# A change to a kernel

A Trainium2 kernel in raw Bass. Each change is traced through the code before it is run; then its result is given, and at the end why.

## The inputs

From the reference program:

~~~python
kernel_name = 'mk_conv_preact_d4_conv_nchw16_156f0f'
~~~

The reference program's inputs, by name, type and shape:

~~~text
x: float32 [64, 16, 128, 128]
L1_conv_weight_int8: float32 [16, 16, 3, 3]
L1_conv_scale_weight: float32 [16]
L1_conv_bias: float32 [16]
L2_conv_filter_w: float32 [16, 16, 5]
L3_conv_weight: float32 [16, 16, 3, 3]
~~~

## The kernel

This version passes the check below. Parts that the changes do not touch are left out, as marked.

~~~python
import concourse.bass as bass
from concourse import mybir
from contextlib import ExitStack
H = 128
C = 16
G = 8
CPG = C // G
RB = 8
NJ = H // RB
PW = H + 4
L = 2
EPS = 1e-5
TINY = 1e-30
MAGIC = 1.5 * 2.0 ** 23
QMAX = 127.0
XUP = 2.0 ** 8
WUP = 2.0 ** 14
SLOTS = 4
B_RING = 6
BPI = H * NJ // 512
HALO2 = [(-2, -2, 0), (-1, -1, 0), (-1, -2, 1), (RB, 1, RB - 1), (RB, 2, RB - 2), (RB + 1, 2, RB - 1)]
def conv_net(nc, x, ident, gmat, gsel, w1, w1h, w2, w2h, w3, w3h, scale_w, bias, x1d, out):
    f32 = mybir.dt.float32
    bf16 = mybir.dt.bfloat16
    f16 = mybir.dt.float16
    ALU = mybir.AluOpType
    ACT = mybir.ActivationFunctionType
    AX = mybir.AxisListType
    B = x.shape[0]
    def need(eng, sem, value):
        if not isinstance(value, int) or value > 0:
            eng.wait_ge(sem, value)
    def stand(eng, sem, value, also, count):
        eng.wait_ge(also, count)
        need(eng, sem, value)
    class Link:
        def __init__(self, eng, sem, base):
            self.eng, self.sem, self.at = eng, sem, base
        def done(self, ins):
            self.at = self.at + 1
            ins.then_inc(self.sem, 1)
            return ins
        def wait(self):
            self.eng.wait_ge(self.sem, self.at)
    def by_row(t, e):
        return t.rearrange("p (q e m) -> p e q m", e=2, m=C)[:, e, :, :]
    def images(step, first, last, turn):
        for i in range(first, last):
            step(i, i // turn, i % turn)
    keep = ExitStack()
    with keep:
        def persistent(name, shape, dt=f32):
            return keep.enter_context(nc.sbuf_tensor(name, shape, dt))
        def sem(name):
            return keep.enter_context(nc.semaphore(name))
# ... lines 56 to 70 left out
        banks = [keep.enter_context(nc.psum_tensor(f"bank{n}", [H, 512], f32)) for n in range(8)]
        FLAT = (NJ + 2) * PW
        taps = (None, 3, 5, 3)
        SK = RB - 1
        SFLAT = FLAT + 2 * RB
        kinds = (None, bf16, f16, f16)
        parts = (None, 1, 2, 2)
        mats = (None, 3, 2, 3)
        outer = (None, 6 * C, H, 6 * C)
        wt = [None] + [persistent(f"wt{l}", [H, parts[l], mats[l], H], kinds[l]) for l in (1, 2, 3)]
        wth = [None] + [persistent(f"wth{l}", [H, 2, 2, H] if l == 2 else [6 * C, parts[l], H], kinds[l])
                        for l in (1, 2, 3)]
        wf = [None] + [persistent(f"wf{l}", [H, taps[l], H]) for l in (1, 2, 3)]
        whf = [None] + [persistent(f"whf{l}", [outer[l], H]) for l in (1, 2, 3)]
        wsum = persistent("wsum", [H, H])
        wtop = [None, None] + [{k: persistent(f"w{k}{l}", [n, 1]) for k, n in (("p", H), ("1", 1), ("s", H), ("i", H), ("u", H))}
                               for l in (2, 3)]
        xn = [None] + [[persistent(f"xn{l}_{n}", [H, parts[l], FLAT], kinds[l]) for n in range(2)] for l in (1, 2, 3)]
        x1s = [persistent(f"X{n}", [H, C, H]) for n in range(2)]
        x1_in = [sem(f"x1_in{n}") for n in range(2)]
        const_loaded = sem("const_loaded")
        w_loaded = sem("w_loaded")
        W_PIECES = 3 + 2 + len(HALO2)
        w_top = sem("w_top")
        w_top_t = sem("w_top_t")
        unscale_ready = sem("unscale_ready")
        w_top_all = sem("w_top_all")
        w_chain = sem("w_chain")
        w_high = sem("w_high")
        w_split = sem("w_split")
        pads_zeroed = sem("pads_zeroed")
        ones_set = sem("ones_set")
        mem = ExitStack()
        with mem:
            def sb(name, shape, dt=f32):
                return mem.enter_context(nc.sbuf_tensor(name, shape, dt))
            X = x1s + [sb(f"X{n}", [H, C, H]) for n in range(2, SLOTS)]
            W = sb("W", [H, C, H])
            W16 = sb("W16", [H, 2, C, H], f16)
            YX = [sb(f"YX{n}", [H, C, 2 * H]) for n in range(2)]
# ... lines 111 to 113 left out
            S = sb("S", [H, C, H])
            AD = sb("AD", [H, G, CPG * H])
# ... lines 116 to 186 left out
            PADS = [(l, n) for l in (1, 2, 3) for n in range(2)]
            NORM = 4
            QUADS = C // 4
            A_FIRST, A_LAST = 1, 3
# ... lines 191 to 196 left out
            def known(i):
                return not isinstance(i, int) or 0 <= i < B
            with nc.Block() as block:
                @block.sync
                def _(sp):
                    def load(n, h, slot):
                        stand(sp, x1_stored[slot], 16 * h, const_loaded, 16 * 5)
                        stand(sp, reached, n - 3, const_loaded, 16 * 5)
                        sp.dma_start(X[slot][:, :, :], x[n, :, :, :]).then_inc(x_loaded[slot], 16)
                    def step(i, h, slot, last=False):
                        if not last:
                            load(i + 3, h + (slot + 3) // SLOTS, (slot + 3) % SLOTS)
                        stand(sp, out_ps, QUADS * (i + 1), const_loaded, 16 * 5)
                        sp.dma_start(x1d[i, :, :, 0:H].rearrange("j (r c) w -> (j r) c w", c=C),
                                     X[slot][:, :, :]).then_inc(x1_stored[slot], 16)
                    sp.dma_start(X[0][:, :, :], x[0, :, :, :]).then_inc(x_loaded[0], 16)
                    for t, s in ((idt, ident), (gm, gmat), (gs, gsel), (swt, scale_w), (bst, bias)):
                        sp.dma_start(t[:, :], s).then_inc(const_loaded, 16)
                    load(1, 0, 1)
                    load(2, 0, 2)
                    for l, body in ((1, w1), (2, w2), (3, w3)):
                        sp.dma_start(wf[l][:, :, :], body).then_inc(w_loaded, 16)
                    for l, rows in ((1, w1h), (3, w3h)):
                        sp.dma_start(whf[l][:, :], rows).then_inc(w_loaded, 16)
                    sp.wait_ge(ones_set, 4)
                    for k, (row, _, o) in enumerate(HALO2):
                        r = row % RB
                        sp.dma_start(whf[2][C * r:C * r + C, C * o:C * o + C],
                                     w2h[C * k:C * k + C, C * o:C * o + C]).then_inc(w_loaded, 16)
                    for i in range(A_FIRST):
                        step(i, i // SLOTS, i % SLOTS)
                    images(step, A_FIRST, B - A_LAST, SLOTS)
                    for i in range(B - A_LAST, B):
                        step(i, i // SLOTS, i % SLOTS, last=i + 3 >= B)
                    for n in range(SLOTS):
                        sp.wait_ge(x1_stored[n], 16 * (B // SLOTS))
                        if n < 2:
                            sp.wait_ge(reached, B - SLOTS + n + 1)
                            sp.dma_start(x1s[n][:, :, :],
                                         x1d[n, :, :, 0:H].rearrange("j p w -> p j w")).then_inc(x1_in[n], 16)
                @block.gpsimd
                def _(pool):
                    nc.gpsimd.memset(ones[:, :], 1.0).then_inc(ones_set, 1)
                    nc.gpsimd.memset(onesm[:, :], 1.0 / (2 * H)).then_inc(ones_set, 1)
                    nc.gpsimd.memset(onesv[:, :], 1.0 / (CPG * H * H)).then_inc(ones_set, 1)
                    nc.gpsimd.memset(whf[2][:, :], 0.0).then_inc(ones_set, 1)
                    nc.gpsimd.memset(wt[2][:, :, :, :], 0.0).then_inc(ones_set, 1)
                    nc.gpsimd.memset(wth[2][:, :, :, :], 0.0).then_inc(ones_set, 1)
                    def zero_pads(k):
                        l, n = PADS[k]
                        nc.gpsimd.memset(xn[l][n][:, :, :], 0.0).then_inc(pads_zeroed, 1)
                    def squares(k, n):
                        mean = m0[:, :] if k == 0 else mean1[:, n, :]
# ... lines 250 to 313 left out
                    def step(i, h, slot):
                        odd = slot % 2
                        prep, post, ahead = known(i + 1), known(i - 1), known(i + 2)
                        for q in range(QUADS):
                            sum12(i, q)
                        if post:
                            squares(1, i - 1)
                        for q in range(QUADS):
                            sum123(i, q)
                        for q in range(QUADS):
                            one_u6(i, q)
                        if ahead:
                            squares(0, i + 2)
                        if post:
                            add_eps(1, i - 1)
                        if prep:
                            first_e(i + 1, 1 - odd, 0)
                        if ahead:
                            add_eps(0, i + 2)
                        if post:
                            deviation(1, i - 1)
                        if prep:
                            first_e(i + 1, 1 - odd, 1)
                        if ahead:
                            deviation(0, i + 2)
                        if prep:
                            first_e(i + 1, 1 - odd, 2)
                            first_e(i + 1, 1 - odd, 3)
                        if ahead:
                            for q in range(QUADS):
                                lower_w(i + 2, q)
                        if 4 <= i < 4 + len(PADS):
                            zero_pads(i - 4)
# ... lines 347 to 367 left out
                def _(act):
# ... lines 369 to 392 left out
                    def copy_out(i, q, into, ps, sb, free=None):
# ... lines 394 to 396 left out
                        nc.scalar.activation(into[:, 4 * q:4 * q + 4, :],
                                             banks[q][:, :].rearrange("p (m w) -> p m w", m=4),
                                             ACT.Copy).then_inc(sb, 1)
                    def transposed(n, odd, q):
                        act.wait_ge(t_ps, 4 * n + q + 1)
                        nc.scalar.activation(YX[odd][:, 4 * q:4 * q + 4, H:2 * H],
                                             banks[4 + q % 2][:, :].rearrange("p (m w) -> p m w", m=4),
                                             ACT.Copy).then_inc(t_used, 1)
                    def upper_weights(l):
                        if l == 1:
                            act.wait_ge(w_loaded, 16 * W_PIECES)
                        else:
                            act.wait_ge(w_chain, (7, 13)[l - 2])
                        if l == 2:
                            act.wait_ge(ones_set, 6)
                            for to, of in ((wt[2], wsum), (wth[2], whf[2])):
                                for e in range(2):
                                    ins = nc.scalar.activation(by_row(to[:, 0, e, :], e), by_row(of[:, :], e), ACT.Copy)
                                ins.then_inc(w_high, 1)
                        else:
                            nc.scalar.activation(wt[l][:, 0, :, :], wf[l][:, :, :], ACT.Copy).then_inc(w_high, 1)
                            nc.scalar.activation(wth[l][:, 0, :], whf[l][:, :], ACT.Copy).then_inc(w_high, 1)
                    def upper_w(n, q):
                        if q == 0:
                            act.wait_ge(w_done, n + 1)
                            need(act, g_ps, 4 * n)
                        at = slice(4 * q, 4 * q + 4)
                        nc.scalar.activation(W16[:, 0, at, :], W[:, at, :], ACT.Copy).then_inc(w_upper, 1)
                    def normalise(n, slot, g):
                        if g == 0:
# ... lines 427 to 492 left out
                def _(dve):
# ... lines 494 to 593 left out
                    def weight_scale(l):
# ... lines 595 to 607 left out
                        else:
                            link.done(nc.vector.tensor_scalar(wf[l][:, :, :], wf[l][:, :, :], w["i"][:, 0:1], WUP,
                                                              ALU.mult, ALU.mult))
                        link.done(nc.vector.tensor_scalar(whf[l][:, :], whf[l][:, :], w["i"][0:outer[l], 0:1], WUP,
                                                          ALU.mult, ALU.mult))
                        nc.vector.tensor_scalar(w["u"][:, :], w["s"][:, :], 1.0 / (XUP * WUP), None,
                                                ALU.mult).then_inc(unscale_ready, 1)
                    def lower_weights(l):
                        dve.wait_ge(w_high, 2 * l)
                        if l == 2:
                            for to, of in ((wt[2], wsum), (wth[2], whf[2])):
                                for e in range(2):
                                    ins = nc.vector.tensor_tensor(by_row(to[:, 1, e, :], e), by_row(of[:, :], e),
                                                                  by_row(to[:, 0, e, :], e), ALU.subtract)
                                ins.then_inc(w_split, 1)
                        else:
                            nc.vector.tensor_tensor(wt[l][:, 1, :, :], wf[l][:, :, :], wt[l][:, 0, :, :],
                                                    ALU.subtract).then_inc(w_split, 1)
                            nc.vector.tensor_tensor(wth[l][:, 1, :], whf[l][:, :], wth[l][:, 0, :],
                                                    ALU.subtract).then_inc(w_split, 1)
                    def bns0(n, h, slot, g0=0, g1=G):
                        if g0 == 0:
                            dve.wait_ge(x_loaded[slot], 16 * h + 16)
                            need(dve, mean_ps[0], n)
                            need(dve, var_ps[0], n)
                        for g in range(g0, g1):
                            bn(0, slot, g)
# ... lines 635 to 751 left out
                def _(pe):
                    def mean(k, n):
                        st = (st0, st1)[k]
                        pe.wait_ge(stats[k], n + 1)
                        need(pe, var_sb[k], n)
                        if k == 0 and n > 1:
                            pe.wait_ge(c_ready, n)
                        nc.tensor.matmul(banks[6 + k][:, 0:2 * G], onesm[:, :],
                                         st[:, :, :].rearrange("p g (a b) -> p g a b", b=3)[:, :, :, 1],
                                         start=True, stop=True).then_inc(mean_ps[k], 1)
                    def var(k, n):
                        dq = small["dq"][k]
                        pe.wait_ge(dev_sq[k], n + 1)
                        nc.tensor.matmul(banks[6 + k][:, 2 * G:4 * G], onesv[:, :], dq[:, :, :], start=True,
                                         stop=True).then_inc(var_ps[k], 1)
# ... lines 767 to 919 left out
                    image_steps(pe, step)
                    pe.wait_ge(w_high, 6)
                    pe.wait_ge(w_split, 4)
                    mean(1, B - 1)
                    var(1, B - 1)
                    pe.wait_ge(top_done, 1)
                    pe.wait_ge(out_ps, QUADS * B)
                    nc.tensor.transpose(banks[0][0:1, 0:H], top[:, :], idt[:, :]).then_inc(top_t, 1)
                    pe.wait_ge(top_max, 1)
                    nc.tensor.matmul(banks[1][:, 0:1], ones[0:1, :], top1[:, :], start=True,
                                     stop=True).then_inc(top_all, 1)
        RUN = NJ * PW - (PW - H)
        HALO1 = [(-1, d, 0) for d in (-1, 0, 1)] + [(RB, d, RB - 1) for d in (-1, 0, 1)]
        HALO = (None, HALO1, HALO2, HALO1)
        with ExitStack() as mem:
            def sb(name, shape, dt=f32):
                return mem.enter_context(nc.sbuf_tensor(name, shape, dt))
            THIRD = 3
            xs = [None, x1s] + [[sb(f"x{l}_{n}", [H, NJ, H]) for n in range(k)] for l, k in ((2, 2), (3, THIRD))]
            T = sb("T", [H, NJ, H])
            xh = [None] + [None if l == 2 else [sb(f"xh{l}_{n}", [6 * C, parts[l], NJ * PW], kinds[l]) for n in range(2)]
                           for l in (1, 2, 3)]
            xk = [sb(f"xk{n}", [H, 2, SFLAT], f16) for n in range(2)]
            F = [None, None] + [sb(f"F{l}", [H, NJ, H]) for l in (2, 3)]
            bst_ = [None, None] + [sb(f"bs{l}", [H, BPI, 6]) for l in (2, 3)]
            dev = [None, None] + [sb(f"dv{l}", [H, 2 * BPI]) for l in (2, 3)]
            PART = 512 // 2
            cols = [None, None] + [{k: sb(f"{k}{l}", [H, 1]) for k in ("m", "s", "q", "ve", "sd", "ra", "rb", "r", "nb")}
                                   for l in (2, 3)]
            def padded(t, part):
                return t[:, part, :].rearrange("p (j w) -> p j w", w=PW)
            scaled_f = [None, None] + [sem(f"scaled_f{l}") for l in (2, 3)]
# ... lines 952 to 957 left out
            normed = [None] + [sem(f"normed{l}") for l in (1, 2, 3)]
            wrapped = sem("wrapped")
            wrap_chain = sem("wrap_chain")
            halo = [None] + [[sem(f"halo{l}_{n}") for n in range(2)] for l in (1, 2, 3)]
            skewed = halo[2]
            xk_zeroed = sem("xk_zeroed")
            conv_ps = [None] + [sem(f"conv_ps{l}") for l in (1, 2, 3)]
            evac = [None] + [sem(f"evac{l}") for l in (1, 2, 3)]
            bst_done = [None, None] + [sem(f"bst_done{l}") for l in (2, 3)]
            gmean = [None, None] + [sem(f"gmean{l}") for l in (2, 3)]
# ... lines 968 to 970 left out
            groot = [None, None] + [sem(f"groot{l}") for l in (2, 3)]
            gchain = [None, None] + [sem(f"gchain{l}") for l in (2, 3)]
            CH = 8
            LATE = (None, 0, 1, 3)
            STEPS = B + LATE[3]
            def there(i):
                return 0 <= i < B
            def xs_of(l, n):
                return xs[l][n % len(xs[l])]
            order = [(l, s - LATE[l], u) for s in range(STEPS) for l in (1, 3, 2) if there(s - LATE[l]) for u in range(BPI)]
            place = {piece: k for k, piece in enumerate(order)}
            def bank_of(l, n, u):
                return banks[place[l, n, u] % B_RING]
            def skew_row(eng, r, n):
                at, to = PW + L, PW + L + SK - r
                eng.dma_start(xk[n % 2][C * r:C * r + C, :, to:to + RUN],
                              xn[2][n % 2][C * r:C * r + C, :, at:at + RUN]).then_inc(skewed[n % 2], 16)
            def halo_copies(eng, l, n, above):
                for k, (row, shift, _) in enumerate(HALO[l]):
                    if (row < 0) == above:
                        r, at = row % RB, (0 if row < 0 else 2 * PW) + L + shift
                        eng.dma_start(xh[l][n % 2][C * k:C * k + C, :, 0:RUN],
                                      xn[l][n % 2][C * r:C * r + C, :, at:at + RUN]).then_inc(halo[l][n % 2], 16)
            with nc.Block() as block:
                @block.sync
                def _(sp):
                    def load(n):
                        stand(sp, evac[1], BPI * (n - 1), w_loaded, 16 * W_PIECES)
                        sp.dma_start(xs_of(1, n)[:, :, :],
                                     x1d[n, :, :, 0:H].rearrange("j p w -> p j w")).then_inc(x1_in[n % 2], 16)
                    def store(n):
                        sp.wait_ge(evac[3], BPI * (n + 1))
                        sp.dma_start(out[n, :, :, :], xs_of(3, n)[:, :, :]).then_inc(out_stored[n % THIRD], 16)
                    sp.wait_ge(normed[1], 1)
                    halo_copies(sp, 1, 0, False)
                    sp.wait_ge(xk_zeroed, 2)
                    for s in range(STEPS):
                        if there(s - 1):
                            sp.wait_ge(normed[2], s)
                            for r in range(RB):
                                skew_row(sp, r, s - 1)
                        if there(s + 2):
                            load(s + 2)
                        if there(s + 1):
                            sp.wait_ge(normed[1], s + 2)
                            halo_copies(sp, 1, s + 1, False)
                        if there(s - 3):
                            store(s - 3)
                        if there(s - 2):
                            sp.wait_ge(wrapped, 2 * (s - 1))
                            halo_copies(sp, 3, s - 2, False)
                    for k in range(THIRD):
                        sp.wait_ge(out_stored[k], 16 * len(range(k, B, THIRD)))
                @block.gpsimd
                def _(pool):
                    def lower(l, n):
                        pool.wait_ge(high[l], n + 1)
                        for a in range(0, NJ, 4):
                            ins = nc.gpsimd.tensor_tensor(padded(xn[l][n % 2], 1)[:, a + 1:a + 5, L:L + H],
                                                          F[l][:, a:a + 4, :],
                                                          padded(xn[l][n % 2], 0)[:, a + 1:a + 5, L:L + H],
                                                          ALU.subtract)
                        ins.then_inc(normed[l], 1)
                    for n in range(2):
                        nc.gpsimd.memset(xk[n][:, :, :], 0.0).then_inc(xk_zeroed, 1)
                    for s in range(STEPS):
                        if there(s - 2):
                            lower(3, s - 2)
                        if there(s):
                            lower(2, s)
                @block.scalar
                def _(act):
                    def wrap(i):
                        v = xn[3][i % 2][:, :, :].rearrange("p s (j w) -> p s j w", w=PW)
                        link = Link(act, wrap_chain, 2 * i)
                        act.wait_ge(normed[3], i + 1)
                        link.done(nc.scalar.activation(v[:, :, 1:NJ + 1, L - 1], v[:, :, 1:NJ + 1, L + H - 1],
                                                       ACT.Copy))
                        link.done(nc.scalar.activation(v[:, :, 1:NJ + 1, L + H], v[:, :, 1:NJ + 1, L], ACT.Copy))
                        link.wait()
                        nc.scalar.activation(v[:, :, 0, :], v[:, :, NJ, :], ACT.Copy).then_inc(wrapped, 1)
                        nc.scalar.activation(v[:, :, NJ + 1, :], v[:, :, 1, :], ACT.Copy).then_inc(wrapped, 1)
                    def quotients(n):
                        act.wait_ge(x1_in[n % 2], 16 * (n // 2) + 16)
                        need(act, normed[1], n)
                        nc.scalar.activation(T[:, :, :], xs_of(1, n)[:, :, :], ACT.Identity, scale=acol[:, n:n + 1],
                                             bias=ncol[:, n:n + 1]).then_inc(quotient, 1)
                    def upper(l, n):
                        act.wait_ge(scale_set[l], n + 1)
                        need(act, normed[l], n)
                        nc.scalar.activation(F[l][:, :, :], xs_of(l, n)[:, :, :], ACT.Identity, scale=cols[l]["r"][:, 0:1],
                                             bias=cols[l]["nb"][:, 0:1]).then_inc(scaled_f[l], 1)
                        act.wait_ge(scaled_f[l], n + 1)
                        nc.scalar.activation(padded(xn[l][n % 2], 0)[:, 1:NJ + 1, L:L + H], F[l][:, :, :],
                                             ACT.Copy).then_inc(high[l], 1)
                    def root(l, n):
                        act.wait_ge(gvar_sb[l], n + 1)
                        nc.scalar.activation(cols[l]["sd"][:, :], cols[l]["ve"][:, :],
                                             ACT.Sqrt).then_inc(groot[l], 1)
                    def first(n):
                        act.wait_ge(normed[1], n + 1)
                        halo_copies(act, 1, n, True)
                        nc.scalar.activation(xs_of(1, n)[:, :, :], xs_of(1, n)[:, :, :], ACT.Identity,
                                             bias=bst[:, 0:1]).then_inc(biased, 1)
                    quotients(0)
                    first(0)
                    for s in range(STEPS):
                        if there(s + 1):
                            quotients(s + 1)
                        if there(s - 2):
                            root(3, s - 2)
                            upper(3, s - 2)
                        if there(s + 1):
                            first(s + 1)
                        if there(s):
                            root(2, s)
                        if there(s - 2):
                            wrap(s - 2)
                            act.wait_ge(wrapped, 2 * (s - 1))
                            halo_copies(act, 3, s - 2, True)
                        if there(s):
                            upper(2, s)
                @block.vector
                def _(dve):
                    def clamp(n):
                        dve.wait_ge(quotient, n + 1)
                        nc.vector.tensor_scalar(T[:, :, :], T[:, :, :], QMAX, MAGIC, ALU.min, ALU.add).then_inc(clamped, 1)
                    def integers(n):
                        dve.wait_ge(clamped, n + 1)
                        nc.vector.tensor_scalar(padded(xn[1][n % 2], 0)[:, 1:NJ + 1, L:L + H], T[:, :, :], MAGIC, -QMAX,
                                                ALU.subtract, ALU.max).then_inc(normed[1], 1)
                    def residual(l, n, u):
                        at = slice(4 * u, 4 * u + 4)
# ... lines 1104 to 1193 left out
                def _(pe):
                    def bank_free(l, n, u):
                        k = place[l, n, u] - B_RING
                        if k >= 0:
                            m, i, v = order[k]
                            pe.wait_ge(evac[m], BPI * i + v + 1)
                    def conv(l, n, u):
                        bank = bank_of(l, n, u)[:, :]
                        if u == 0:
                            pe.wait_ge(normed[l], n + 1)
                            if l == 3:
                                pe.wait_ge(wrapped, 2 * n + 2)
                        bank_free(l, n, u)
                        products = [(0, 0)] if l == 1 else [(0, 0), (0, 1), (1, 0)]
                        for k in range(taps[l]):
                            at = L + k - taps[l] // 2
                            for a, b in products:
                                v = padded(xn[l][n % 2], b)[:, 4 * u + 1:4 * u + 5, at:at + H]
                                nc.tensor.matmul(bank, wt[l][:, a, k, :], v, start=(k == a == b == 0), stop=False)
                        if u == 0:
                            pe.wait_ge(halo[l][n % 2], 16 * 6 * (n // 2 + 1))
                        for a, b in products:
                            v = xh[l][n % 2][:, b, :].rearrange("p (j w) -> p j w", w=PW)[:, 4 * u:4 * u + 4, 0:H]
                            ins = nc.tensor.matmul(bank, wth[l][:, a, :], v, start=False, stop=(a, b) == products[-1])
                        ins.then_inc(conv_ps[l], 1)
                    def diagonals(n, u):
                        bank = bank_of(2, n, u)
                        if u == 0:
                            pe.wait_ge(skewed[n % 2], 16 * RB * (n // 2 + 1))
                        bank_free(2, n, u)
                        def rows(b, o, back):
                            at = (4 * u + 1) * PW + L + SK - o + back * (PW + RB)
                            return xk[n % 2][:, b, at:at + 4 * PW].rearrange("p (j w) -> p j w", w=PW)[:, :, 0:H]
                        for a, b in [(0, 0), (0, 1), (1, 0)]:
                            for e in range(2):
                                for q in range(4):
                                    nc.tensor.matmul(bank[32 * q:32 * q + 32, :], wt[2][:, a, e, 32 * q:32 * q + 32],
                                                     rows(b, 2 * q + e, 0), start=(a == b == e == 0),
                                                     stop=(a == e == 1 and q in (1, 2)))
                            for e in range(2):
                                for q, back in ((0, -1), (3, 1)):
                                    ins = nc.tensor.matmul(bank[32 * q:32 * q + 32, :], wth[2][:, a, e, 32 * q:32 * q + 32],
                                                           rows(b, 2 * q + e, back), start=False, stop=(a == e == 1))
                        ins.then_inc(conv_ps[2], 1)
                    def mean(l, n):
                        pe.wait_ge(bst_done[l], n + 1)
                        need(pe, gvar_sb[l], n)
                        nc.tensor.matmul(banks[4 + l][:, 0:1], gm[:, :], cols[l]["s"][:, :], start=True,
                                         stop=True).then_inc(gmean[l], 1)
                    def var(l, n):
                        pe.wait_ge(spread[l], n + 1)
                        nc.tensor.matmul(banks[4 + l][:, 1:2], gm[:, :], cols[l]["q"][:, :], start=True,
                                         stop=True).then_inc(gvar[l], 1)
                    for s in range(STEPS):
                        if there(s):
                            for u in range(BPI):
                                conv(1, s, u)
                        if there(s - 2):
                            mean(3, s - 2)
                        for u in range(BPI):
                            if there(s - 3):
                                conv(3, s - 3, u)
                            if there(s - 2) and u == 0:
                                var(3, s - 2)
                            if there(s):
                                if u == 1:
                                    mean(2, s)
                                if u == 3:
                                    var(2, s)
                        if there(s - 1):
                            for u in range(BPI):
                                diagonals(s - 1, u)
def kernel(x, L1_conv_weight_int8, L1_conv_scale_weight, L1_conv_bias, L2_conv_filter_w, L3_conv_weight):
    import numpy as np
    import concourse.bacc as bacc
# ... lines 1269 to 1271 left out
    B = x.shape[0]
# ... lines 1273 to 1283 left out
        for k, (row, s, o) in enumerate(rows):
            t[k, :, o, :] = w[(slice(None), slice(None)) + row_tap(row - o, s)].T
        return t.reshape(len(rows) * C, RB * C)
    def square(d, s):
        return (d + 1, s + 1) if abs(d) <= 1 else None
    def diagonal(d, s):
        return (s + 2,) if d == s else None
# ... lines 1291 to 1294 left out
    same = np.arange(RB * C) % C // CPG
    arrays = {
# ... lines 1297 to 1303 left out
        "scale_w": np.ascontiguousarray(np.tile(np.asarray(L1_conv_scale_weight), RB)[:, None]),
        "bias": np.ascontiguousarray(np.tile(np.asarray(L1_conv_bias), RB)[:, None]),
# ... lines 1306 to 1308 left out
    args = [nc.dram_tensor(f"in_{k}", a.shape, f32, kind="ExternalInput").ap() for k, a in arrays.items()]
    x1d = nc.dram_tensor("x1_scratch", (B, NJ, RB * C, H + 16), f32, kind="Internal").ap()
    out = nc.dram_tensor("out_0", (B, RB * C, NJ, H), f32, kind="ExternalOutput").ap()
# ... lines 1312 to 1316 left out
~~~

## The check

Each version is built for the chip and then run in the instruction-level simulator with its race detector on. The run must end, and the outputs must be finite and agree with the reference within bounds. A version can fail by a data race, a semaphore race, a deadlock, NaN or inf, wrong values, a read of memory that it has not written, or a refusal by the build. The simulator fills memory that was never written with NaN and refuses most reads of bytes that still belong to an earlier tile. The race detector takes semaphore waits and drains, with what follows from them, as order. Queue order serves between TensorE's matmuls and transposes, except in the row-tile case below; on another engine it does not order a compute instruction's write after an earlier compute instruction's read, whatever the distance. It also counts as data races, when nothing orders them, two engines on one PSUM bank and 32-partition quadrant, reads included; two matmuls from different row tiles of one tiling mode into one bank and quadrant; and two Pool instructions in which different Q7 cores both read or both write the same 16 partitions, the cores being counted from each operand's start partition. A wait on an engine's compute instruction covers its earlier compute instructions. Most reads of SBUF or PSUM bytes last written under another tensor's name are refused, padding included.

## Change 1, to the kernel above

~~~diff
--- before.py
+++ after.py
@@ -18,6 +18,7 @@
 SLOTS = 4
 B_RING = 6
 BPI = H * NJ // 512
+HALO1 = [(-1, d, 0) for d in (-1, 0, 1)] + [(RB, d, RB - 1) for d in (-1, 0, 1)]
 HALO2 = [(-2, -2, 0), (-1, -1, 0), (-1, -2, 1), (RB, 1, RB - 1), (RB, 2, RB - 2), (RB + 1, 2, RB - 1)]
 def conv_net(nc, x, ident, gmat, gsel, w1, w1h, w2, w2h, w3, w3h, scale_w, bias, x1d, out):
     f32 = mybir.dt.float32
@@ -76,12 +77,14 @@
         kinds = (None, bf16, f16, f16)
         parts = (None, 1, 2, 2)
         mats = (None, 3, 2, 3)
-        outer = (None, 6 * C, H, 6 * C)
+        edges = (None, [(row, d + 1, o) for row, d, o in HALO1], [(row, 0, o) for row, _, o in HALO2],
+                 [(row, d + 1, o) for row, d, o in HALO1])
+        planes = (None, 3, 1, 3)
         wt = [None] + [persistent(f"wt{l}", [H, parts[l], mats[l], H], kinds[l]) for l in (1, 2, 3)]
-        wth = [None] + [persistent(f"wth{l}", [H, 2, 2, H] if l == 2 else [6 * C, parts[l], H], kinds[l])
+        wth = [None] + [persistent(f"wth{l}", [H, 2, 2, H] if l == 2 else [H, parts[l], 3, H], kinds[l])
                         for l in (1, 2, 3)]
         wf = [None] + [persistent(f"wf{l}", [H, taps[l], H]) for l in (1, 2, 3)]
-        whf = [None] + [persistent(f"whf{l}", [outer[l], H]) for l in (1, 2, 3)]
+        whf = [None] + [persistent(f"whf{l}", [H, planes[l], H]) for l in (1, 2, 3)]
         wsum = persistent("wsum", [H, H])
         wtop = [None, None] + [{k: persistent(f"w{k}{l}", [n, 1]) for k, n in (("p", H), ("1", 1), ("s", H), ("i", H), ("u", H))}
                                for l in (2, 3)]
@@ -90,7 +93,7 @@
         x1_in = [sem(f"x1_in{n}") for n in range(2)]
         const_loaded = sem("const_loaded")
         w_loaded = sem("w_loaded")
-        W_PIECES = 3 + 2 + len(HALO2)
+        W_PIECES = 3 + sum(len(edges[l]) for l in (1, 2, 3))
         w_top = sem("w_top")
         w_top_t = sem("w_top_t")
         unscale_ready = sem("unscale_ready")
@@ -216,13 +219,12 @@
                     load(2, 0, 2)
                     for l, body in ((1, w1), (2, w2), (3, w3)):
                         sp.dma_start(wf[l][:, :, :], body).then_inc(w_loaded, 16)
-                    for l, rows in ((1, w1h), (3, w3h)):
-                        sp.dma_start(whf[l][:, :], rows).then_inc(w_loaded, 16)
-                    sp.wait_ge(ones_set, 4)
-                    for k, (row, _, o) in enumerate(HALO2):
-                        r = row % RB
-                        sp.dma_start(whf[2][C * r:C * r + C, C * o:C * o + C],
-                                     w2h[C * k:C * k + C, C * o:C * o + C]).then_inc(w_loaded, 16)
+                    sp.wait_ge(ones_set, 6)
+                    for l, rows in ((1, w1h), (2, w2h), (3, w3h)):
+                        for k, (row, plane, o) in enumerate(edges[l]):
+                            r = row % RB
+                            sp.dma_start(whf[l][C * r:C * r + C, plane, C * o:C * o + C],
+                                         rows[C * k:C * k + C, C * o:C * o + C]).then_inc(w_loaded, 16)
                     for i in range(A_FIRST):
                         step(i, i // SLOTS, i % SLOTS)
                     images(step, A_FIRST, B - A_LAST, SLOTS)
@@ -239,7 +241,8 @@
                     nc.gpsimd.memset(ones[:, :], 1.0).then_inc(ones_set, 1)
                     nc.gpsimd.memset(onesm[:, :], 1.0 / (2 * H)).then_inc(ones_set, 1)
                     nc.gpsimd.memset(onesv[:, :], 1.0 / (CPG * H * H)).then_inc(ones_set, 1)
-                    nc.gpsimd.memset(whf[2][:, :], 0.0).then_inc(ones_set, 1)
+                    for l in (1, 2, 3):
+                        nc.gpsimd.memset(whf[l][:, :, :], 0.0).then_inc(ones_set, 1)
                     nc.gpsimd.memset(wt[2][:, :, :, :], 0.0).then_inc(ones_set, 1)
                     nc.gpsimd.memset(wth[2][:, :, :, :], 0.0).then_inc(ones_set, 1)
                     def zero_pads(k):
@@ -408,14 +411,14 @@
                         else:
                             act.wait_ge(w_chain, (7, 13)[l - 2])
                         if l == 2:
-                            act.wait_ge(ones_set, 6)
-                            for to, of in ((wt[2], wsum), (wth[2], whf[2])):
+                            act.wait_ge(ones_set, 8)
+                            for to, of in ((wt[2], wsum[:, :]), (wth[2], whf[2][:, 0, :])):
                                 for e in range(2):
-                                    ins = nc.scalar.activation(by_row(to[:, 0, e, :], e), by_row(of[:, :], e), ACT.Copy)
+                                    ins = nc.scalar.activation(by_row(to[:, 0, e, :], e), by_row(of, e), ACT.Copy)
                                 ins.then_inc(w_high, 1)
                         else:
                             nc.scalar.activation(wt[l][:, 0, :, :], wf[l][:, :, :], ACT.Copy).then_inc(w_high, 1)
-                            nc.scalar.activation(wth[l][:, 0, :], whf[l][:, :], ACT.Copy).then_inc(w_high, 1)
+                            nc.scalar.activation(wth[l][:, 0, :, :], whf[l][:, :, :], ACT.Copy).then_inc(w_high, 1)
                     def upper_w(n, q):
                         if q == 0:
                             act.wait_ge(w_done, n + 1)
@@ -608,22 +611,22 @@
                         else:
                             link.done(nc.vector.tensor_scalar(wf[l][:, :, :], wf[l][:, :, :], w["i"][:, 0:1], WUP,
                                                               ALU.mult, ALU.mult))
-                        link.done(nc.vector.tensor_scalar(whf[l][:, :], whf[l][:, :], w["i"][0:outer[l], 0:1], WUP,
+                        link.done(nc.vector.tensor_scalar(whf[l][:, :, :], whf[l][:, :, :], w["i"][:, 0:1], WUP,
                                                           ALU.mult, ALU.mult))
                         nc.vector.tensor_scalar(w["u"][:, :], w["s"][:, :], 1.0 / (XUP * WUP), None,
                                                 ALU.mult).then_inc(unscale_ready, 1)
                     def lower_weights(l):
                         dve.wait_ge(w_high, 2 * l)
                         if l == 2:
-                            for to, of in ((wt[2], wsum), (wth[2], whf[2])):
+                            for to, of in ((wt[2], wsum[:, :]), (wth[2], whf[2][:, 0, :])):
                                 for e in range(2):
-                                    ins = nc.vector.tensor_tensor(by_row(to[:, 1, e, :], e), by_row(of[:, :], e),
+                                    ins = nc.vector.tensor_tensor(by_row(to[:, 1, e, :], e), by_row(of, e),
                                                                   by_row(to[:, 0, e, :], e), ALU.subtract)
                                 ins.then_inc(w_split, 1)
                         else:
                             nc.vector.tensor_tensor(wt[l][:, 1, :, :], wf[l][:, :, :], wt[l][:, 0, :, :],
                                                     ALU.subtract).then_inc(w_split, 1)
-                            nc.vector.tensor_tensor(wth[l][:, 1, :], whf[l][:, :], wth[l][:, 0, :],
+                            nc.vector.tensor_tensor(wth[l][:, 1, :, :], whf[l][:, :, :], wth[l][:, 0, :, :],
                                                     ALU.subtract).then_inc(w_split, 1)
                     def bns0(n, h, slot, g0=0, g1=G):
                         if g0 == 0:
@@ -929,16 +932,12 @@
                     nc.tensor.matmul(banks[1][:, 0:1], ones[0:1, :], top1[:, :], start=True,
                                      stop=True).then_inc(top_all, 1)
         RUN = NJ * PW - (PW - H)
-        HALO1 = [(-1, d, 0) for d in (-1, 0, 1)] + [(RB, d, RB - 1) for d in (-1, 0, 1)]
-        HALO = (None, HALO1, HALO2, HALO1)
         with ExitStack() as mem:
             def sb(name, shape, dt=f32):
                 return mem.enter_context(nc.sbuf_tensor(name, shape, dt))
             THIRD = 3
             xs = [None, x1s] + [[sb(f"x{l}_{n}", [H, NJ, H]) for n in range(k)] for l, k in ((2, 2), (3, THIRD))]
             T = sb("T", [H, NJ, H])
-            xh = [None] + [None if l == 2 else [sb(f"xh{l}_{n}", [6 * C, parts[l], NJ * PW], kinds[l]) for n in range(2)]
-                           for l in (1, 2, 3)]
             xk = [sb(f"xk{n}", [H, 2, SFLAT], f16) for n in range(2)]
             F = [None, None] + [sb(f"F{l}", [H, NJ, H]) for l in (2, 3)]
             bst_ = [None, None] + [sb(f"bs{l}", [H, BPI, 6]) for l in (2, 3)]
@@ -958,9 +957,9 @@
             normed = [None] + [sem(f"normed{l}") for l in (1, 2, 3)]
             wrapped = sem("wrapped")
             wrap_chain = sem("wrap_chain")
-            halo = [None] + [[sem(f"halo{l}_{n}") for n in range(2)] for l in (1, 2, 3)]
-            skewed = halo[2]
+            skewed = [sem(f"skewed{n}") for n in range(2)]
             xk_zeroed = sem("xk_zeroed")
+            upper_ps = sem("upper_ps")
             conv_ps = [None] + [sem(f"conv_ps{l}") for l in (1, 2, 3)]
             evac = [None] + [sem(f"evac{l}") for l in (1, 2, 3)]
             bst_done = [None, None] + [sem(f"bst_done{l}") for l in (2, 3)]
@@ -971,6 +970,7 @@
             groot = [None, None] + [sem(f"groot{l}") for l in (2, 3)]
             gchain = [None, None] + [sem(f"gchain{l}") for l in (2, 3)]
             CH = 8
+            GAP = BEHIND = 2
             LATE = (None, 0, 1, 3)
             STEPS = B + LATE[3]
             def there(i):
@@ -979,18 +979,10 @@
                 return xs[l][n % len(xs[l])]
             order = [(l, s - LATE[l], u) for s in range(STEPS) for l in (1, 3, 2) if there(s - LATE[l]) for u in range(BPI)]
             place = {piece: k for k, piece in enumerate(order)}
+            products = (None, [(0, 0)], [(0, 0), (0, 1), (1, 0)], [(0, 0), (0, 1), (1, 0)])
+            length = [None] + [len(products[l]) * mats[l] for l in (1, 2, 3)]
             def bank_of(l, n, u):
                 return banks[place[l, n, u] % B_RING]
-            def skew_row(eng, r, n):
-                at, to = PW + L, PW + L + SK - r
-                eng.dma_start(xk[n % 2][C * r:C * r + C, :, to:to + RUN],
-                              xn[2][n % 2][C * r:C * r + C, :, at:at + RUN]).then_inc(skewed[n % 2], 16)
-            def halo_copies(eng, l, n, above):
-                for k, (row, shift, _) in enumerate(HALO[l]):
-                    if (row < 0) == above:
-                        r, at = row % RB, (0 if row < 0 else 2 * PW) + L + shift
-                        eng.dma_start(xh[l][n % 2][C * k:C * k + C, :, 0:RUN],
-                                      xn[l][n % 2][C * r:C * r + C, :, at:at + RUN]).then_inc(halo[l][n % 2], 16)
             with nc.Block() as block:
                 @block.sync
                 def _(sp):
@@ -1001,24 +993,23 @@
                     def store(n):
                         sp.wait_ge(evac[3], BPI * (n + 1))
                         sp.dma_start(out[n, :, :, :], xs_of(3, n)[:, :, :]).then_inc(out_stored[n % THIRD], 16)
-                    sp.wait_ge(normed[1], 1)
-                    halo_copies(sp, 1, 0, False)
+                    def skew(n, part):
+                        for r in range(RB):
+                            at, to = PW + L, PW + L + SK - r
+                            sp.dma_start(xk[n % 2][C * r:C * r + C, part, to:to + RUN],
+                                         xn[2][n % 2][C * r:C * r + C, part, at:at + RUN]).then_inc(skewed[n % 2], 16)
                     sp.wait_ge(xk_zeroed, 2)
                     for s in range(STEPS):
-                        if there(s - 1):
-                            sp.wait_ge(normed[2], s)
-                            for r in range(RB):
-                                skew_row(sp, r, s - 1)
                         if there(s + 2):
                             load(s + 2)
-                        if there(s + 1):
-                            sp.wait_ge(normed[1], s + 2)
-                            halo_copies(sp, 1, s + 1, False)
                         if there(s - 3):
                             store(s - 3)
-                        if there(s - 2):
-                            sp.wait_ge(wrapped, 2 * (s - 1))
-                            halo_copies(sp, 3, s - 2, False)
+                        if there(s):
+                            need(sp, conv_ps[2], BPI * (s - 1))
+                            sp.wait_ge(high[2], s + 1)
+                            skew(s, 0)
+                            sp.wait_ge(normed[2], s + 1)
+                            skew(s, 1)
                     for k in range(THIRD):
                         sp.wait_ge(out_stored[k], 16 * len(range(k, B, THIRD)))
                 @block.gpsimd
@@ -1069,7 +1060,6 @@
                                              ACT.Sqrt).then_inc(groot[l], 1)
                     def first(n):
                         act.wait_ge(normed[1], n + 1)
-                        halo_copies(act, 1, n, True)
                         nc.scalar.activation(xs_of(1, n)[:, :, :], xs_of(1, n)[:, :, :], ACT.Identity,
                                              bias=bst[:, 0:1]).then_inc(biased, 1)
                     quotients(0)
@@ -1084,12 +1074,9 @@
                             first(s + 1)
                         if there(s):
                             root(2, s)
+                            upper(2, s)
                         if there(s - 2):
                             wrap(s - 2)
-                            act.wait_ge(wrapped, 2 * (s - 1))
-                            halo_copies(act, 3, s - 2, True)
-                        if there(s):
-                            upper(2, s)
                 @block.vector
                 def _(dve):
                     def clamp(n):
@@ -1197,45 +1184,40 @@
                         if k >= 0:
                             m, i, v = order[k]
                             pe.wait_ge(evac[m], BPI * i + v + 1)
-                    def conv(l, n, u):
-                        bank = bank_of(l, n, u)[:, :]
-                        if u == 0:
+                    def ready(l, n):
+                        if l == 2:
+                            pe.wait_ge(skewed[n % 2], 16 * 2 * RB * (n // 2 + 1))
+                        else:
                             pe.wait_ge(normed[l], n + 1)
                             if l == 3:
                                 pe.wait_ge(wrapped, 2 * n + 2)
-                        bank_free(l, n, u)
-                        products = [(0, 0)] if l == 1 else [(0, 0), (0, 1), (1, 0)]
-                        for k in range(taps[l]):
-                            at = L + k - taps[l] // 2
-                            for a, b in products:
-                                v = padded(xn[l][n % 2], b)[:, 4 * u + 1:4 * u + 5, at:at + H]
-                                nc.tensor.matmul(bank, wt[l][:, a, k, :], v, start=(k == a == b == 0), stop=False)
-                        if u == 0:
-                            pe.wait_ge(halo[l][n % 2], 16 * 6 * (n // 2 + 1))
-                        for a, b in products:
-                            v = xh[l][n % 2][:, b, :].rearrange("p (j w) -> p j w", w=PW)[:, 4 * u:4 * u + 4, 0:H]
-                            ins = nc.tensor.matmul(bank, wth[l][:, a, :], v, start=False, stop=(a, b) == products[-1])
-                        ins.then_inc(conv_ps[l], 1)
-                    def diagonals(n, u):
-                        bank = bank_of(2, n, u)
-                        if u == 0:
-                            pe.wait_ge(skewed[n % 2], 16 * RB * (n // 2 + 1))
-                        bank_free(2, n, u)
-                        def rows(b, o, back):
-                            at = (4 * u + 1) * PW + L + SK - o + back * (PW + RB)
-                            return xk[n % 2][:, b, at:at + 4 * PW].rearrange("p (j w) -> p j w", w=PW)[:, :, 0:H]
-                        for a, b in [(0, 0), (0, 1), (1, 0)]:
-                            for e in range(2):
-                                for q in range(4):
-                                    nc.tensor.matmul(bank[32 * q:32 * q + 32, :], wt[2][:, a, e, 32 * q:32 * q + 32],
-                                                     rows(b, 2 * q + e, 0), start=(a == b == e == 0),
-                                                     stop=(a == e == 1 and q in (1, 2)))
-                            for e in range(2):
-                                for q, back in ((0, -1), (3, 1)):
-                                    ins = nc.tensor.matmul(bank[32 * q:32 * q + 32, :], wth[2][:, a, e, 32 * q:32 * q + 32],
-                                                           rows(b, 2 * q + e, back), start=False, stop=(a == e == 1))
-                        ins.then_inc(conv_ps[2], 1)
+                    def strips(l, n, u, half, i):
+                        a, b = products[l][i // mats[l]]
+                        k = i % mats[l]
+                        if half == 0 and i == 0:
+                            if u == 0:
+                                ready(l, n)
+                            bank_free(l, n, u)
+                        bank = bank_of(l, n, u)
+                        part = slice(64 * half, 64 * half + 64)
+                        for q in range(4):
+                            back = {(1, 0): -1, (0, 3): 1}.get((half, q), 0)
+                            cols_ = slice(32 * q, 32 * q + 32)
+                            w = (wth if back else wt)[l][part, a, k, cols_]
+                            if l == 2:
+                                at = (4 * u + 1) * PW + L + SK - (2 * q + k) + back * (PW + RB)
+                                v = xk[n % 2][part, b, at:at + 4 * PW].rearrange("p (j w) -> p j w", w=PW)[:, :, 0:H]
+                            else:
+                                at = 4 * u + 1 + back
+                                v = padded(xn[l][n % 2], b)[part, at:at + 4, L + k - 1:L + k - 1 + H]
+                            ins = nc.tensor.matmul(bank[cols_, :], w, v, start=(half == i == 0),
+                                                   stop=(half == 1 and i == length[l] - 1))
+                        if half == 1 and i == length[l] - 1:
+                            ins.then_inc(conv_ps[l], 1)
+                        if half == 0 and i == length[l] - 1:
+                            ins.then_inc(upper_ps, 1)
                     def mean(l, n):
+                        finish(l - 1, n, BPI - 1)
                         pe.wait_ge(bst_done[l], n + 1)
                         need(pe, gvar_sb[l], n)
                         nc.tensor.matmul(banks[4 + l][:, 0:1], gm[:, :], cols[l]["s"][:, :], start=True,
@@ -1244,25 +1226,48 @@
                         pe.wait_ge(spread[l], n + 1)
                         nc.tensor.matmul(banks[4 + l][:, 1:2], gm[:, :], cols[l]["q"][:, :], start=True,
                                          stop=True).then_inc(gvar[l], 1)
+                    below = [0, 0]
+                    def lower_strips():
+                        k, i = below
+                        if i == 0:
+                            pe.wait_ge(upper_ps, k + 1)
+                        strips(*order[k], 1, i)
+                        below[:] = [k, i + 1] if i + 1 < length[order[k][0]] else [k + 1, 0]
+                    def piece(l, n, u):
+                        k = place[l, n, u]
+                        for i in range(length[l]):
+                            strips(l, n, u, 0, i)
+                            if below[0] < k - (i < GAP):
+                                lower_strips()
+                        while below[0] < k - BEHIND:
+                            lower_strips()
+                    def finish(l, n, u):
+                        k = place[l, n, u]
+                        while below[0] <= k:
+                            lower_strips()
                     for s in range(STEPS):
-                        if there(s):
-                            for u in range(BPI):
-                                conv(1, s, u)
+                        for u in range(BPI):
+                            if there(s):
+                                piece(1, s, u)
                         if there(s - 2):
                             mean(3, s - 2)
                         for u in range(BPI):
                             if there(s - 3):
-                                conv(3, s - 3, u)
+                                piece(3, s - 3, u)
                             if there(s - 2) and u == 0:
+                                if there(s):
+                                    finish(1, s, BPI - 2)
                                 var(3, s - 2)
-                            if there(s):
-                                if u == 1:
-                                    mean(2, s)
-                                if u == 3:
-                                    var(2, s)
-                        if there(s - 1):
-                            for u in range(BPI):
-                                diagonals(s - 1, u)
+                            if there(s) and u == 1:
+                                mean(2, s)
+                        for u in range(BPI):
+                            if there(s - 1):
+                                piece(2, s - 1, u)
+                            if there(s) and u == 0:
+                                if there(s - 3):
+                                    finish(3, s - 3, 0)
+                                var(2, s)
+                    finish(*order[-1])
 def kernel(x, L1_conv_weight_int8, L1_conv_scale_weight, L1_conv_bias, L2_conv_filter_w, L3_conv_weight):
     import numpy as np
     import concourse.bacc as bacc
~~~

### Trace

1. Hunks in order.
- HALO1 moves to module level. `edges` and `planes` replace `outer`.
- `wth[1]`, `wth[3]` become [H, parts, 3, H]; `whf[l]` becomes [H, planes, H].
- `W_PIECES` is derived from `edges`.
- SP loads the halo weights as 18 small DMAs after `ones_set` 6. Pool zeroes three `whf` tensors. Act waits 8.
- The weight scale, upper and lower copies use the new shapes.
- `xh`, `halo` and the copies go; `skewed`, `upper_ps`, `GAP`, `BEHIND`, `products`, `length` come.
- SP skews by part at step s. Act runs `upper(2, s)` before `wrap(s - 2)`.
- PE splits each piece into row halves with `strips`, `piece`, `lower_strips`, `finish`; `var(2, s)` moves after `piece(2, s-1, 0)`.

2. Weight loading. Pool increments `ones_set` for ones, onesm, onesv and whf 1, 2, 3 (value 6), then wt[2] and wth[2] (8). SP waits 6 before any DMA into `whf`, so zeroing precedes loading. Act waits 8 before writing wt[2] and wth[2], and DVE follows it through `w_high` 4. Pieces: 3 + 6 + 6 + 6 = 21 DMAs; SP issues 3 + 18 = 21, and readers wait for the full 336. The counts agree.

3. Weight content. For layer 1, HALO1 entry k=0 is (-1, -1, 0): r = 7, plane 0, columns 0:16, source rows 0:16. Entry 5 is (8, 1, 7): r = 0, plane 2, columns 112:128. The source block is `t[k, :, o, :]`, nonzero only at o, so copying only those columns loses nothing. Layer 2 puts its six entries in plane 0, as before. `HALO1` is defined before `conv_net` runs. All 128 partitions of `whf` are written, so scaling with `w["i"][:, 0:1]` reads no unwritten bytes.

4. Do the halves cover every product? Output quadrant q holds rows 2q and 2q+1; half 0 holds input rows 0 to 3 and half 1 rows 4 to 7.
- Half 1, q=0 uses `wth` with back -1. Body outputs 0, 1 need at most rows 0 to 3 (reach 2), so the omitted body is zero. The halo rows 6, 7 are in half 1.
- Half 0, q=3: outputs 6, 7 need body rows 4 and up, so the omitted body is zero. Halo rows 0, 1 are in half 0.
- Half 0 q=2 and half 1 q=1 take the body and cover the cross terms.

5. Indices. Layers 1 and 3: `at = 4u+1+back`; u=0, back=-1 gives block 0; u=3, back=+1 gives 14 to 17 of 18 blocks. Column `L+k-1` equals shift k-1 and plane d+1. The old copies read the same pad blocks. Layer 2 keeps the expression `(4u+1)*PW+L+SK-o+back*(PW+RB)`, so bounds are unchanged. Mats k=0,1 match e.

6. Operands. Stationary is 64 partitions by 32 columns, moving 64 by 512, starting at partition 0 or 64; output starts at 32q. Both operands share a start partition and one bank holds the output. The Trainium skill's tensor engine page puts tile positions at 32-multiples, which these meet.

7. Do the two row tiles collide in one bank and quadrant? The Trainium skill (PSUM) says different row tiles must be synchronised by software. Half 0's last q=3 matmul increments `upper_ps`; half 1 of piece k begins with `pe.wait_ge(upper_ps, k + 1)`. Increments come in piece order. `start` is true only for half 0, i=0, once for each quadrant, so half 1 accumulates. Interleaved uppers belong to later pieces.

8. Bank reuse and PE progress. After piece k-1, `below[0] >= k-3`, so piece k-6 has its lower half issued before `bank_free` waits on its evac. Distinct pieces in flight are at most three apart in six banks. Lengths are 3, 6, 9. First trip: k=0 issues three uppers only; k=1, i=2 gives `0 < 1` and one lower strip. A middle layer 3 piece does seven or more strips of its predecessor when it has them. At the end `finish(*order[-1])` finishes (3, B-1, 3). Every `finish` target has been issued before its call.

9. xk reuse. `skew(s, ·)` overwrites `xk[s % 2]`, read by image s-2. SP waits `conv_ps[2]` 4(s-1), incremented on lower halves, which themselves follow the uppers. Skewed totals: 2 × 8 × 16 = 256 per image, and PE waits 256(n//2+1). The n+2 increments start only after conv n, so no partial count is ambiguous. Part 0 needs `high[2]`, part 1 `normed[2]`; both writers are covered.

10. xn[2] reuse: `upper(2, s)` overwrites the source of skew s-2. It waits `scale_set[2]`, which follows `var(2, s)`, which follows PE's skewed waits for s-1 and s-2. That closes it.

11. xn[3] and xn[1] are now read directly by PE. `upper(3, s-2)` follows `var(3, s-2)`; the preceding `mean` calls `finish(2, s-2, 3)`, later in order than (3, s-4, 3), so its reads are done. For xn[1], the load of image n waits evac[1] of n-2, and integers(n) follow it. Both close, also in the tail.

12. Cycles. SP step s: load waits evac[1] through s, finished by `mean(2, s)`. Store waits (3, s-3, 3), whose lower half is forced by piece (2, s-1, 2), or in the tail by later layer 3 pieces or the last `finish`; layer 2 pieces need skew s-1, already issued. Skew s waits `var(2, s)`, after `piece(2, s-1, 0)`. Act's `upper(2, s)` before `wrap(s-2)` delays wrapped only until PE step s's var; PE uses it at s+1. No cycle in printed lines.

13. DVE order. At `mean(2, s)`, lower (3, s-3, 0) may have only 7 of 9 strips. If DVE evacuated that piece before `bst_done[2]`, it would hang. The DVE lines are left out. The explicit `finish(3, s-3, 0)` before `var(2, s)` places that evac between the two, if anything.

14. Space. whf grows by 2048 bytes and wth by 1536 for both phases, 3584 in all; phase two loses 25344 of xh. Phase one's total cannot be formed from the printed lines.

15. Nothing printed fails. The riskiest new access is half 1 accumulating into half 0's bank, closed by the `upper_ps` wait. The remaining doubt is the unseen DVE order and the phase-one space. The forecast is a pass.

Verdict before the run: it passes the check (chance of passing: 73 in 100).

### Result

The version passed the check. It also gave the right result on a Trainium2 chip.

## Why change 1 passed

A near version failed with a data race:

~~~text
PsumBankConflict: PSUM bank conflict (core 0): PE WRITE(bank0) and the earlier PE WRITE(bank0) both use PSUM bank 0, partitions 0-31, and nothing orders them: the earlier instruction is PE instruction #12687 and engine PE is only synchronized with PE instructions through #12678. PSUM collision: two Tensor Engine matmuls from different row tiles (stationary operands at SBUF partitions 0 and 64, tiling mode 64x32) write the same PSUM bank quadrant (partitions 0-31 and 0-31) without ordering. The PE array runs different row tiles of one tiling mode concurrently; on trn2 this is NRT error 1004 (PSUM_COLLISION) at 4 or more fp32 columns per matmul and silently wrong sums at 1-2 columns.
[cut]
~~~

From that version to this one:

~~~diff
--- before.py
+++ after.py
@@ -971,5 +971,5 @@
             gchain = [None, None] + [sem(f"gchain{l}") for l in (2, 3)]
             CH = 8
-            BEHIND = 2
+            GAP = BEHIND = 2
             LATE = (None, 0, 1, 3)
             STEPS = B + LATE[3]
@@ -1230,4 +1230,6 @@
                     def lower_strips():
                         k, i = below
+                        if i == 0:
+                            pe.wait_ge(upper_ps, k + 1)
                         strips(*order[k], 1, i)
                         below[:] = [k, i + 1] if i + 1 < length[order[k][0]] else [k + 1, 0]
@@ -1236,5 +1238,5 @@
                         for i in range(length[l]):
                             strips(l, n, u, 0, i)
-                            if below[0] < k - (i == 0):
+                            if below[0] < k - (i < GAP):
                                 lower_strips()
                         while below[0] < k - BEHIND:
@@ -1243,6 +1245,4 @@
                         k = place[l, n, u]
                         while below[0] <= k:
-                            if below[1] == 0:
-                                pe.wait_ge(upper_ps, below[0] + 1)
                             lower_strips()
                     for s in range(STEPS):
@@ -1256,4 +1256,6 @@
                                 piece(3, s - 3, u)
                             if there(s - 2) and u == 0:
+                                if there(s):
+                                    finish(1, s, BPI - 2)
                                 var(3, s - 2)
                             if there(s) and u == 1:
@@ -1263,4 +1265,6 @@
                                 piece(2, s - 1, u)
                             if there(s) and u == 0:
+                                if there(s - 3):
+                                    finish(3, s - 3, 0)
                                 var(2, s)
                     finish(*order[-1])
~~~

Each output piece is now built in one PSUM bank from two row tiles. `strips` with `half` 0 takes its weights from partition 0, and with `half` 1 from partition 64. Both write the same four 32-partition quadrants. The Trainium skill's PSUM page says different row tiles must not access one bank at the same time, and that software must synchronise them. Queue order is therefore not enough.

The line that keeps this right is `pe.wait_ge(upper_ps, k + 1)` in `lower_strips`. It runs before the first lower strip of every piece. `upper_ps` rises on the last matmul of the last upper strip, and a wait on an instruction covers the earlier ones, so all four quadrants are complete. Later lower strips follow that wait on PE. Between pieces, `bank_free` waits for `evac`, which follows `conv_ps` from the last lower matmul.

The near version had this wait only inside `finish`, under `if below[1] == 0`. The lower strips that `piece` issued had none. Its message fits: two PE writes to bank 0, partitions 0-31, with stationary operands at partitions 0 and 64, and synchronisation only through #12678. The message does not name the source lines; an upper strip followed by a lower strip of one piece, issued from `piece`, is the likely pair.

The trace in hindsight. The forecast was right. Step 7 decided it: it named the row-tile hazard and the `upper_ps` wait that orders it, and step 8 kept pieces in flight within six banks.

One statement in step 8 is loose: "seven or more strips of its predecessor" holds, but only as exactly seven. At `i` 0 and 1 the test is `below[0] < k - 1`, which excludes the predecessor, so a nine-strip layer 3 piece gives it at most seven. The other lower strips go to earlier pieces.

Step 13 rested on left-out DVE lines, and step 14 could not form the phase-one total. The pass settles both for this version: no deadlock arose and the build found space.

To carry over. When a matmul is split over row tiles of one tiling mode that accumulate into one PSUM bank and quadrant, check that every path that issues the second tile first has a wait that covers the first tile's last matmul, or an explicit drain, not only the path that drains leftovers.
